# A change to a kernel

A Trainium2 kernel in raw Bass. Each change is traced through the code before it is run; then its result is given, and at the end why.

## The inputs

From the reference program:

~~~python
kernel_name = 'mk_adj_preln_d2_adj_512_130db9'
_drawn_inputs = setup_inputs
def setup_inputs(seed: int = 0):
    np.random.seed(seed)
    _w = jnp.asarray
    def _rec_inputs():
        import jax
        import jax.numpy as jnp
        _gk = jax.random.key(seed)
        x = 7.22e-05 + 1 * jax.random.normal(jax.random.fold_in(_gk, 1), (64, 256, 512), jnp.float32)
        _a = jax.random.bernoulli(jax.random.fold_in(_gk, 2), 0.125, (64, 256, 256))
        _a = jnp.logical_or(_a, jnp.swapaxes(_a, -1, -2))
        _a = jnp.logical_or(_a, jnp.eye(256, dtype=bool))
        _af = _a.astype(jnp.float32)
        _af = _af * jax.random.uniform(jax.random.fold_in(_gk, 3), (64, 256, 256), jnp.float32, 0.05, 1)
        adj = _af
        return x, adj
    x, adj = _rec_inputs()
    def _L0_gnn_setup():
        import jax, jax.numpy as jnp
        import numpy as np
        B, N, D = (8, 2048, 512)
        key = jax.random.key(seed)
        ks = jax.random.split(key, 8)
        scale = 0.5 / np.sqrt(D)
        x = jax.random.normal(ks[0], (B, N, D), dtype=jnp.float32)
        adj = jax.random.uniform(ks[1], (B, N, N), dtype=jnp.float32)
        Wq_w = jax.random.normal(ks[2], (D, D), dtype=jnp.float32) * scale
        Wk_w = jax.random.normal(ks[3], (D, D), dtype=jnp.float32) * scale
        Wv_w = jax.random.normal(ks[4], (D, D), dtype=jnp.float32) * scale
        Wq_b = jnp.zeros((D,), dtype=jnp.float32)
        Wk_b = jnp.zeros((D,), dtype=jnp.float32)
        Wv_b = jnp.zeros((D,), dtype=jnp.float32)
        return {'x': x, 'adj': adj, 'Wq_w': Wq_w, 'Wq_b': Wq_b, 'Wk_w': Wk_w, 'Wk_b': Wk_b, 'Wv_w': Wv_w, 'Wv_b': Wv_b}
    _L0_gnn_all = _L0_gnn_setup()
    _L0_gnn_in = {k: v for k, v in _L0_gnn_all.items() if k in ('Wq_w', 'Wq_b', 'Wk_w', 'Wk_b', 'Wv_w', 'Wv_b', )}
    del _L0_gnn_all
    def _L1_gnn_setup():
        import jax, jax.numpy as jnp
        import numpy as np
        EPS = 1e-06
        key = jax.random.key(seed)
        k1, k2, k3 = jax.random.split(key, 3)
        B, N, F, O = (8, 4096, 512, 512)
        x = jax.random.normal(k1, (B, N, F), dtype=jnp.float32)
        adj = jax.random.uniform(k2, (B, N, N), dtype=jnp.float32)
        W = jax.random.normal(k3, (O, 2 * F), dtype=jnp.float32) * (1.0 / np.sqrt(2 * F))
        return {'x': x, 'adj': adj, 'W': W}
    _L1_gnn_all = _L1_gnn_setup()
    _L1_gnn_in = {k: v for k, v in _L1_gnn_all.items() if k in ('W', )}
    del _L1_gnn_all
    return {
        "x": x,
        "adj": adj,
        "L0_gnn_Wq_w": _L0_gnn_in["Wq_w"],
        "L0_gnn_Wq_b": _L0_gnn_in["Wq_b"],
        "L0_gnn_Wk_w": _L0_gnn_in["Wk_w"],
        "L0_gnn_Wk_b": _L0_gnn_in["Wk_b"],
        "L0_gnn_Wv_w": _L0_gnn_in["Wv_w"],
        "L0_gnn_Wv_b": _L0_gnn_in["Wv_b"],
        "L1_gnn_W": _L1_gnn_in["W"],
    }
def setup_inputs(seed=0):
    import zlib
    import numpy as np
    out = dict(_drawn_inputs(seed))
    spreads = {'L0_gnn_Wq_b': (0.0, 0.1), 'L0_gnn_Wk_b': (0.0, 0.1), 'L0_gnn_Wv_b': (0.0, 0.1)}
    factors = {}
    for name, (base, spread) in spreads.items():
        noise = np.random.default_rng([zlib.crc32(name.encode()), seed]).standard_normal(out[name].shape)
        drawn = base * np.exp(spread * noise) if base else spread * noise
        out[name] = jnp.asarray(drawn.astype(out[name].dtype))
    for name, factor in factors.items():
        out[name] = (out[name] * factor).astype(out[name].dtype)
    return out
~~~

## The kernel

This version passes the check below. Parts that the changes do not touch are left out, as marked.

~~~python
from contextlib import ExitStack
import concourse.bass as bass
from concourse import mybir
F32 = mybir.dt.float32
F32R = mybir.dt.float32r
I32 = mybir.dt.int32
ALU = mybir.AluOpType
ACT = mybir.ActivationFunctionType
AX_X = mybir.AxisListType.X
P = 128
LN_EPS = 1e-5
DEG_EPS = 1e-6
Q = 32
L0_BANK, L1_BANK, TR_BANK = 0, 4, 6
KP_BANK = (7, 4, 5, 6)
def gnn_layers(nc, x, x_t, adj, adj_t, wq, bq, wk, bk, wv_t, bv, w1_t, out):
    graphs, nodes, dim = x.shape
    G = 2
    PAIRS = graphs // G
    NT = nodes // P
    T = G * NT
    DT = dim // P
    N = T * P
# ... lines 24 to 28 left out
    turned_d = nc.dram_tensor("turned_store", (2, G, P // Q, Q, P // Q, DT * NT * Q), F32, kind="Internal").ap()
    with ExitStack() as ctx:
        def sb(name, shape, dt=F32):
            return ctx.enter_context(nc.sbuf_tensor(name, shape, dt))
        def sem(name):
            return ctx.enter_context(nc.semaphore(name))
        n_h, n_l = sb("n_h", [P, DT, dim], F32R), sb("n_l", [P, DT, dim], F32R)
        wv_h, wv_l = sb("wv_h", [P, DT, dim], F32R), sb("wv_l", [P, DT, dim], F32R)
        wa_h, wa_l = sb("wa_h", [P, DT, dim], F32R), sb("wa_l", [P, DT, dim], F32R)
        wb_h, wb_l = sb("wb_h", [P, DT, dim], F32R), sb("wb_l", [P, DT, dim], F32R)
        hT_h, hT_l = sb("hT_h", [P, DT, N], F32R), sb("hT_l", [P, DT, N], F32R)
        gT_h, gT_l = sb("gT_h", [P, DT, N], F32R), sb("gT_l", [P, DT, N], F32R)
        kz_h, kz_l = sb("kz_h", [P, 4, 512], F32R), sb("kz_l", [P, 4, 512], F32R)
        v_h, v_l = sb("v_h", [P, T, dim], F32R), sb("v_l", [P, T, dim], F32R)
        w_h, w_l = sb("w_h", [P, G, NT, nodes], F32R), sb("w_l", [P, G, NT, nodes], F32R)
        at_h, at_l = sb("at_h", [P, T, nodes], F32R), sb("at_l", [P, T, nodes], F32R)
        x_in = sb("x_in", [P, T, dim])
        xb = sb("xb", [P, T, dim])
        x1 = sb("x1", [P, T, dim])
        h = sb("h", [P, T, dim])
        y = sb("y", [P, dim])
        adjT = sb("adjT", [P, T, nodes])
        sum_h, sum_l = sb("sum_h", [P, G, nodes], F32R), sb("sum_l", [P, G, nodes], F32R)
        w = sb("w", [P, G, NT, nodes])
        adj_in = w[:, :, :, :].rearrange("p g t n -> p (g t) n")
        wb_parts = w[:, :, :, :].rearrange("p g t n -> p g (t n)")
        blocks = sb("blocks", [P, Q // 8, DT, NT, Q])
        turned = sb("turned", [P, G, P // Q, DT, NT, Q])
        blocks_w = blocks[:, :, :, :, :].rearrange("p j c t b -> p (j c t b)").rearrange("p (t o) -> p t o", o=dim)
        turned_w = turned[:, :, :, :, :, :].rearrange("p g i c t b -> p (g i c t b)").rearrange("p (t o) -> p t o", o=dim)
        weight_pieces = [((wv_h, wv_l), slice(0, DT), wv_t, turned_w),
                         ((wa_h, wa_l), slice(0, 2), w1_t[0:dim], blocks_w),
                         ((wa_h, wa_l), slice(2, DT), w1_t[0:dim], wb_parts),
                         ((wb_h, wb_l), slice(0, DT), w1_t[dim:2 * dim], x1[:, :, :])]
        PIECES = len(weight_pieces)
        ident = sb("ident", [P, P])
        diagonal = sb("diagonal", [P, P], I32)
        ones = sb("ones", [P, 2], F32R)
        minus_half = sb("minus_half", [P, NT])
        bv_b = sb("bv_b", [P, dim])
        u_b = sb("u_b", [P, dim])
        bq_c, bk_c = sb("bq_c", [P, DT]), sb("bk_c", [P, DT])
        kp_bias = sb("kp_bias", [P, DT])
        bqk = sb("bqk", [P, 1])
# ... lines 73 to 81 left out
        bank = [ctx.enter_context(nc.psum_tensor(f"bank{b}", [P, 512], F32)) for b in range(8)]
# ... lines 83 to 94 left out
        h_moved, g_moved = [sem(f"h_moved{g}") for g in range(G)], [sem(f"g_moved{g}") for g in range(G)]
        out_stored = [sem(f"out_stored{t}") for t in range(T)]
        stats_done = [sem(f"stats_done{n}") for n in range(2)]
        aggr_done = [sem(f"aggr_done{n}") for n in range(2)]
        moments_done = [sem(f"moments_done{n}") for n in range(2)]
        rstd_done = [sem(f"rstd_done{n}") for n in range(2)]
        shift_done = [sem(f"shift_done{n}") for n in range(2)]
        h_done = [sem(f"h_done{n}") for n in range(2)]
        key_bias_done, xb_done = sem("key_bias_done"), sem("xb_done")
        deg_done = sem("deg_done")
        first_psum, first_high, first_split = sem("first_psum"), sem("first_high"), sem("first_split")
        last_psum, last_high, last_split = sem("last_psum"), sem("last_high"), sem("last_split")
        hT_high, hT_split = sem("hT_high"), sem("hT_split")
        gT_high, gT_split = sem("gT_high"), sem("gT_split")
        at_high, at_split = sem("at_high"), sem("at_split")
        kp_psum, kp_high, kp_split = sem("kp_psum"), sem("kp_high"), sem("kp_split")
        v_psum, v_high, v_split = sem("v_psum"), sem("v_high"), sem("v_split")
        z_psum, z_high, z_split = sem("z_psum"), sem("z_high"), sem("z_split")
        score_psum, exp_done = sem("score_psum"), sem("exp_done")
        w_done, w_high, w_split, w_summed = sem("w_done"), sem("w_high"), sem("w_split"), sem("w_summed")
        sum_taken = sem("sum_taken")
        sum_high, sum_split = sem("sum_high"), sem("sum_split")
        sum_psum, sum_inv_done = sem("sum_psum"), sem("sum_inv_done")
        av_psum, x1_done = sem("av_psum"), sem("x1_done")
        ha_psum, ha_copied = sem("ha_psum"), sem("ha_copied")
        az_psum, y_done, x2_done = sem("az_psum"), sem("y_done"), sem("x2_done")
        def steps(engine, step):
            step(0, layer1=False)
            step(1)
            with engine.Fori(2, PAIRS - 1) as i:
                step(i)
            step(PAIRS - 1, more=False)
            step(PAIRS, layer0=False, more=False)
        def turned_tile(t):
            return turned[:, t // NT, :, :, t % NT, :].rearrange("p i c b -> p c i b")
        def by_blocks(transposed, t):
            return transposed[:, :, t * P:(t + 1) * P].rearrange("p c (i b) -> p c i b", b=Q)
        def split_w(engine, i, g):
            engine.wait_ge(w_high, G * i + g + 1)
            engine.tensor_tensor(w_l[:, g], w[:, g], w_h[:, g].bitcast(F32), ALU.subtract).then_inc(w_split, 1)
            engine.wait_ge(w_split, G * i + g + 1)
            engine.tensor_tensor(w[:, g, 0, :], w[:, g, 0, :], w[:, g, 1, :], ALU.add).then_inc(w_summed, 1)
        block = ctx.enter_context(nc.Block())
        @block.sync
        def _(sp):
            def load_x(i):
                sp.dma_start(x_in[:, :, :], x_d[i]).then_inc(x_loaded, 16)
            def load_adjT(i):
                sp.dma_start(adjT[:, :, :], adjT_d[i]).then_inc(adjT_loaded, 16)
            def store_blocks(k, g, blocks_done, count, stored):
                sp.wait_ge(blocks_done, count)
                sp.dma_start(turned_d[k, g].rearrange("i a j n -> (i a) (j n)"),
                             blocks[:, :, :, :, :].rearrange("p j c t b -> p (j c t b)")).then_inc(stored[g], 16)
            def load_turned(k, g, stored, count, moved):
                sp.wait_ge(stored[g], 16 * count)
                for jj in range(P // Q):
                    sp.dma_start(turned[jj * Q:(jj + 1) * Q, g].rearrange("a i c t b -> a i (c t b)"),
                                 turned_d[k, g, :, :, jj].rearrange("i a n -> a i n")).then_inc(moved[g], 16)
            for o in range(DT):
                rows = slice(o * P, (o + 1) * P)
                sp.dma_start(x1[:, o, :], wq[rows]).then_inc(wqk_loaded[o], 16)
                sp.dma_start(xb[:, o, :], wk[rows]).then_inc(wqk_loaded[o], 16)
            sp.dma_start(bq_c[:, :], bq.rearrange("(t p) -> p t", p=P),
                         allow_slow_non_contiguous=True).then_inc(bias_loaded, 16)
            sp.dma_start(bk_c[:, :], bk.rearrange("(t p) -> p t", p=P),
                         allow_slow_non_contiguous=True).then_inc(bias_loaded, 16)
            load_x(0)
            sp.dma_start(bv_b[:, :], bv.rearrange("(a d) -> a d", a=1).to_broadcast([P, dim])).then_inc(bv_loaded, 16)
            load_adjT(0)
            def load_weight(n):
                _, tiles, src, place = weight_pieces[n]
                sp.dma_start(place, src.rearrange("(t p) o -> p t o", p=P)[:, tiles, :]).then_inc(weight_loaded[n], 16)
# ... lines 167 to 171 left out
            load_weight(2)
            def step(i, layer0=True, layer1=True, more=True):
                j = i - 1
                if layer1 and more:
                    sp.wait_ge(xb_done, T * (i + 1))
                    load_x(i + 1)
                if layer0 and layer1:
                    store_blocks(1, 0, g_turned, T * j + NT, g_stored)
                    load_turned(1, 0, g_stored, j + 1, g_moved)
# ... lines 181 to 184 left out
                if more:
# ... lines 186 to 188 left out
                    load_turned(0, 1, h_stored, i + 1, h_moved)
                if layer0:
                    sp.wait_ge(sum_split, i + 1)
                    sp.dma_start(adj_in, adj_d[i]).then_inc(adj_loaded, 16)
                if layer1:
                    for t in range(T):
                        sp.wait_ge(x2_done, T * j + t + 1)
                        sp.dma_start(out_d[j, t], (x1 if layer0 else x_in)[:, t, :]).then_inc(out_stored[t], 16)
                if more:
                    sp.wait_ge(at_split, i + 1)
# ... lines 199 to 203 left out
        def _(pool):
            pool.memset(minus_half[:, :], -0.5).then_inc(consts, 1)
            pool.memset(y[:, :], 1.0).then_inc(consts, 1)
            pool.memset(ident[:, :], 0.0).then_inc(ident_zero, 1)
            pool.wait_ge(ident_zero, 1)
            pool.affine_select(out=ident[:, :], in_=ident[:, :], compare_op=ALU.not_equal, fill=1.0,
                               base=0, pattern=[[-1, P]], channel_multiplier=1).then_inc(ident_done, 1)
            pool.wait_ge(ident_done, 1)
            pool.tensor_scalar(diagonal[:, :], ident[:, :], -1.0, None, ALU.mult).then_inc(diagonal_done, 1)
            def scale_and_shift(n, i, graphs=range(G)):
                for g in graphs:
                    tiles = slice(NT * g, NT * g + NT)
                    pool.wait_ge(moments_done[n], 2 * (G * i + g + 1))
                    pool.tensor_tensor(rs[n][:, 0, tiles], var_eps[n][:, tiles], minus_half[:, :],
                                       ALU.pow).then_inc(rstd_done[n], 1)
                    pool.wait_ge(rstd_done[n], 2 * (G * i + g) + 1)
                    pool.tensor_tensor(half_rstd[n][:, tiles], rs[n][:, 0, tiles], minus_half[:, :],
                                       ALU.mult).then_inc(rstd_done[n], 1)
                    pool.wait_ge(rstd_done[n], 2 * (G * i + g) + 2)
                    pool.tensor_tensor(rs[n][:, 1, tiles], mean_sum[n][:, tiles], half_rstd[n][:, tiles],
                                       ALU.mult).then_inc(shift_done[n], 1)
            def add_bv(i, t):
                if t == 0:
                    pool.wait_ge(x_loaded, 16 * (i + 1))
                pool.tensor_tensor(xb[:, t, :], x_in[:, t, :], bv_b[:, :], ALU.add).then_inc(xb_done, 1)
            def low_tile(dst, high, t, high_done, count, done):
                pool.wait_ge(high_done, count)
                pool.tensor_tensor(by_blocks(dst, t), turned_tile(t), by_blocks(high, t).bitcast(F32),
                                   ALU.subtract).then_inc(done, 1)
            def low_gT(j, t):
                low_tile(gT_l, gT_h, t, gT_high, T * j + t + 1, gT_split)
            def low_hT(i, t):
                low_tile(hT_l, hT_h, t, hT_high, T * (i - 1) + t + 1, hT_split)
            pool.wait_ge(consts, 2)
            pool.tensor_copy(ones[:, :], y[:, 0:2]).then_inc(consts, 1)
            scale_and_shift(0, 0)
            pool.wait_ge(bv_loaded, 16)
            pool.wait_ge(setup_psum, DT + 1)
            def step(i, layer0=True, layer1=True, more=True):
                j = i - 1
                if not layer0:
                    return
                if layer1:
                    for t in range(T):
                        pool.wait_ge(x1_done, T * j + t + 1)
                        add_bv(i, t)
                        if t > 0:
                            scale_and_shift(1, j, range(t - 1, min(t, G)))
                else:
                    for t in range(T):
                        add_bv(0, t)
                    scale_and_shift(0, 1)
                if layer1:
                    low_gT(j, 0)
                    low_gT(j, 1)
                    split_w(pool, i, 0)
                    low_gT(j, 2)
                    low_gT(j, 3)
                if layer1 and more:
                    scale_and_shift(0, i + 1)
                if layer1:
                    split_w(pool, i, 1)
                pool.wait_ge(sum_high, i + 1)
                pool.tensor_tensor(sum_l[:, :, :], w[:, :, 0, :], sum_h[:, :, :].bitcast(F32),
                                   ALU.subtract).then_inc(sum_split, 1)
                if more:
                    for t in range(T if layer1 else NT):
                        low_hT(i + 1, t)
                else:
                    scale_and_shift(1, i)
                pool.wait_ge(at_high, i + 1)
                pool.tensor_tensor(at_l[:, :, :], adjT[:, :, :], at_h[:, :, :].bitcast(F32),
                                   ALU.subtract).then_inc(at_split, 1)
            steps(pool, step)
        @block.tensor
        def _(pe):
            def product(dst, terms, start=True, stop=True):
                for n, (lh, ll, rh, rl) in enumerate(terms):
                    first, last = start and n == 0, stop and n == len(terms) - 1
                    pe.matmul(dst, lh, rh, start=first, stop=False)
                    pe.matmul(dst, lh, rl, start=False, stop=False)
                    mm = pe.matmul(dst, ll, rh, start=False, stop=last)
                return mm
            def turn_h(dst, tile):
                for t in range(T):
                    mm = pe.transpose(dst[:, t * P:(t + 1) * P], h[:, t, tile * P:(tile + 1) * P], ident[:, :])
                return mm
            def turn_first(dt):
                if dt == 0:
                    pe.wait_ge(h_done[0], T)
                if dt >= 2:
                    pe.wait_ge(first_split, dt - 1)
                turn_h(bank[TR_BANK + dt % 2], dt).then_inc(first_psum, 1)
            for o in range(DT):
                pe.wait_ge(wqk_loaded[o], 32)
                for t in range(DT):
                    mm = pe.matmul(bank[t][:, :], xb[:, o, t * P:(t + 1) * P], x1[:, o, :],
                                   start=(o == 0), stop=(o == DT - 1))
                    if o == DT - 1:
                        mm.then_inc(setup_psum, 1)
            pe.wait_ge(ident_done, 1)
            turn_first(0)
# ... lines 306 to 308 left out
            ones_f = y[:, 0:P]
            pe.matmul(bank[5][:, :], ones_f, wb_parts[:, 0, :], start=True, stop=True).then_inc(setup_psum, 1)
            turn_first(2)
            turn_first(3)
            for t in range(DT):
                pe.matmul(bank[4][:, t:t + 1], wb_parts[:, 1, t * P:(t + 1) * P], ones_f[:, 0:1], start=True, stop=True)
            pe.matmul(bank[4][:, DT:DT + 1], ones_f, sums[:, 0:1], start=True, stop=True).then_inc(setup_psum, 1)
            pe.wait_ge(n_split, DT)
            def step(i, layer0=True, layer1=True, more=True):
                j = i - 1
                first = isinstance(i, int) and i == 1
                g_h, g_l = (gT_h, gT_l) if layer0 else (hT_h, hT_l)
                def kp(dt):
                    if dt == 0:
# ... lines 323 to 339 left out
                def turn_last(dt):
                    if dt == 0:
                        pe.wait_ge(h_done[1], T * PAIRS)
                        pe.wait_ge(sum_inv_done, PAIRS)
                    if dt >= 2:
                        pe.wait_ge(last_split, dt - 1)
                    turn_h(bank[TR_BANK + dt % 2], dt).then_inc(last_psum, 1)
                def scores(g):
                    queries = slice(g * nodes, (g + 1) * nodes)
                    for kt in range(NT):
# ... lines 350 to 353 left out
                        if g == 0 and kt == 0:
                            if layer1:
                                pe.wait_ge(x1_done, T * (j + 1))
                            pe.wait_ge(kp_split, DT * i + DT - 1)
                            product(dst, terms[:-1], stop=False)
                            pe.wait_ge(kp_split, DT * (i + 1))
                            product(dst, terms[-1:], start=False)
                        else:
                            mm = product(dst, terms)
                    mm.then_inc(score_psum, 1)
                def project(dst, src_h, src_l, t, m_h, m_l):
                    rows = slice(t * P, (t + 1) * P)
                    return product(dst, [(src_h[:, c, rows], src_l[:, c, rows], m_h[:, c, :], m_l[:, c, :])
                                         for c in range(DT)])
                def z(t):
                    if layer0:
                        pe.wait_ge(gT_split, T * j + t + 1)
                    elif t == 0:
                        pe.wait_ge(last_split, DT)
                    if t == 0 and first:
                        pe.wait_ge(weight_split, PIECES)
                    if t >= 2:
                        pe.wait_ge(z_split, T * j + t - 1)
                    elif not first:
                        pe.wait_ge((ha_copied, y_done)[t], T * j)
                    project(bank[L1_BANK + t % 2][:, :], g_h, g_l, t, wb_h, wb_l).then_inc(z_psum, 1)
                def v(t):
                    if t == 0:
                        pe.wait_ge(*((x1_done, T * j + 1) if layer1 else (weight_split, 1)))
                    if t >= 2:
                        pe.wait_ge(exp_done, NT * (G * i + t - 1))
                    project(bank[L0_BANK + (t + 2) % 4][:, :], hT_h, hT_l, t, wv_h, wv_l).then_inc(v_psum, 1)
                def layer1_products(t):
                    g, it = divmod(t, NT)
                    if t == 0:
                        pe.wait_ge(z_split, T * j + 3)
                    else:
                        pe.wait_ge(ha_copied, T * j + t)
                    project(bank[L1_BANK][:, :], g_h, g_l, t, wa_h, wa_l).then_inc(ha_psum, 1)
                    if t == 0:
                        pe.wait_ge(z_split, T * (j + 1))
                        pe.wait_ge(at_split, j + 1)
                    else:
                        pe.wait_ge(y_done, T * j + t)
                    rows = slice(it * P, (it + 1) * P)
                    tiles = range(NT * g, NT * (g + 1))
                    product(bank[L1_BANK + 1][:, :],
                            [(at_h[:, c, rows], at_l[:, c, rows], kz_h[:, c, :], kz_l[:, c, :]) for c in tiles]
                            ).then_inc(az_psum, 1)
                def sums():
                    pe.wait_ge(sum_split, i + 1)
                    if not layer1:
                        pe.wait_ge(consts, 3)
                    pe.wait_ge(kp_split, DT * (i + 1))
                    every, all_ones = bank[TR_BANK][:, :], ones[:, 0:1].to_broadcast([P, P])
                    pe.matmul(every, all_ones, sum_h[:, :, :].rearrange("p g n -> p (g n)"), start=True, stop=False)
                    mm = pe.matmul(every, all_ones, sum_l[:, :, :].rearrange("p g n -> p (g n)"), start=False, stop=True)
                    mm.then_inc(sum_psum, 1)
                def av(t):
                    g, qt = divmod(t, NT)
                    if qt == 0:
                        pe.wait_ge(v_split, T * i + NT * (g + 1))
                        pe.wait_ge(w_split, G * i + g + 1)
                    cols = slice(qt * P, (qt + 1) * P)
                    product(bank[L0_BANK + (t + 2) % 4][:, :],
                            [(w_h[:, g, c, cols], w_l[:, g, c, cols], v_h[:, NT * g + c, :], v_l[:, NT * g + c, :])
                             for c in range(NT)]).then_inc(av_psum, 1)
                if layer0:
                    for dt in range(DT):
                        kp(dt)
                    v(0)
                    scores(0)
                    scores(1)
                    for t in range(1, T):
                        v(t)
                if layer1:
                    for t in range(T):
                        z(t)
                if layer1 and more:
                    for t in range(T):
                        layer1_products(t)
                        if t == 1:
                            sums()
                if layer0:
                    if not (layer1 and more):
                        sums()
                    for t in range(T):
                        av(t)
                if not more:
                    layer1_products(0)
                    layer1_products(1)
                    if layer0:
                        turn_last(0)
                        turn_last(1)
                    layer1_products(2)
                    if layer0:
                        turn_last(2)
                        turn_last(3)
# ... lines 452 to 454 left out
        def _(act):
            def high(dst, src, full, count, done):
                act.wait_ge(full, count)
                nc.scalar.activation(dst, src, ACT.Copy).then_inc(done, 1)
            def relu_norm(n, src, i, t):
                if t % NT == 0:
                    act.wait_ge(shift_done[n], G * i + t // NT + 1)
                nc.scalar.activation(h[:, t, :], src[:, t, :], ACT.Relu, bias=rs[n][:, 1, t:t + 1],
                                     scale=rs[n][:, 0, t:t + 1]).then_inc(h_done[n], 1)
            def high_hT(i, t):
                if t == 0:
                    act.wait_ge(v_psum, T * i)
                if t % NT == 0:
                    act.wait_ge(h_moved[t // NT], 64 * i)
                nc.scalar.activation(by_blocks(hT_h, t), turned_tile(t), ACT.Copy).then_inc(hT_high, 1)
            for t in range(T):
                relu_norm(0, x_in, 0, t)
# ... lines 472 to 475 left out
            def high_weight(n):
                (hi, _), tiles, _, place = weight_pieces[n]
                act.wait_ge(weight_loaded[n], 16)
                nc.scalar.activation(hi[:, tiles, :], place, ACT.Copy).then_inc(weight_high, 1)
            high_weight(0)
            high_weight(1)
            def step(i, layer0=True, layer1=True, more=True):
                j = i - 1
                first = isinstance(i, int) and i == 1
                def high_kp(dt):
                    if dt == 0 and not layer1:
                        act.wait_ge(bias_columns_done, 2)
                    act.wait_ge(kp_psum, DT * i + dt + 1)
                    nc.scalar.activation(kz_h[:, dt, :], bank[KP_BANK[dt]][:, :], ACT.Identity,
                                         bias=kp_bias[:, dt:dt + 1]).then_inc(kp_high, 1)
                def high_gT(t):
                    if t % NT == 0:
                        act.wait_ge(g_moved[t // NT], 64 * (j + 1))
                    nc.scalar.activation(by_blocks(gT_h, t), turned_tile(t), ACT.Copy).then_inc(gT_high, 1)
                def high_last(dt):
                    high(hT_h[:, dt, :], bank[TR_BANK + dt % 2][:, :], last_psum, dt + 1, last_high)
                def copy_ha(t):
                    act.wait_ge(ha_psum, T * j + t + 1)
                    if not (first and t == 0):
                        act.wait_ge(x2_done, T * j + t)
                    nc.scalar.activation(y[:, :], bank[L1_BANK][:, :], ACT.Copy).then_inc(ha_copied, 1)
                def exp(g):
                    if g == 0:
                        act.wait_ge(key_bias_done, T * (i + 1))
                        if layer1:
                            act.wait_ge(deg_done, 3 * j + 1)
                    act.wait_ge(score_psum, G * i + g + 1)
                    for kt in range(NT):
                        nc.scalar.activation(w[:, g, kt, :], bank[L0_BANK + g][:, kt * nodes:(kt + 1) * nodes], ACT.Exp,
                                             bias=key_bias[:, NT * g + kt:NT * g + kt + 1]).then_inc(exp_done, 1)
                def high_z(t):
                    high(kz_h[:, t, :], bank[L1_BANK + t % 2][:, :], z_psum, T * j + t + 1, z_high)
                def high_v(t):
                    high(v_h[:, t, :], bank[L0_BANK + (t + 2) % 4][:, :], v_psum, T * i + t + 1, v_high)
                def high_w(g):
                    act.wait_ge(w_done, G * i + g + 1)
                    nc.scalar.activation(w_h[:, g], w[:, g], ACT.Copy).then_inc(w_high, 1)
                def high_sum():
                    act.wait_ge(w_summed, G * (i + 1))
                    nc.scalar.activation(sum_h[:, :, :], w[:, :, 0, :], ACT.Copy).then_inc(sum_high, 1)
                def next_h(t):
                    if t == 0:
                        act.wait_ge(*((g_turned, T * (j + 1)) if layer1 else (key_bias_done, T)))
                    relu_norm(0, x_in, i + 1, t)
                if not layer1:
                    for dt in range(DT - 1):
                        high_kp(dt)
                    next_h(0)
                    next_h(1)
                    high_kp(DT - 1)
                    next_h(2)
                    next_h(3)
                    high_weight(2)
                    high_v(0)
                    act.wait_ge(weight_split, 3)
                    exp(0)
                    exp(1)
                    high_w(0)
                    high_w(1)
                    high_v(1)
                    high_weight(3)
                    high_sum()
                    high_v(2)
                    high_v(3)
                    for t in range(T):
                        high_hT(1, t)
                elif layer0:
                    high_kp(0)
                    if layer1:
                        act.wait_ge(key_bias_done, T * (i + 1))
                        relu_norm(1, x1, j, 0)
                        relu_norm(1, x1, j, 1)
                    high_kp(1)
                    if layer1:
                        relu_norm(1, x1, j, 2)
                        relu_norm(1, x1, j, 3)
                    high_kp(2)
                    high_kp(3)
                    high_v(0)
                    exp(0)
                    if layer1:
                        high_gT(0)
                        high_gT(1)
                    exp(1)
                    high_w(0)
                    if layer1:
                        high_gT(2)
                        high_gT(3)
                    high_w(1)
                    for t in range(1, T):
                        high_v(t)
                if layer1:
                    high_z(0)
                    if more:
                        next_h(0)
                        next_h(1)
                    high_z(1)
                    if more:
                        next_h(2)
                        next_h(3)
                    high_z(2)
                    if layer0:
                        high_sum()
                    high_z(3)
                if layer1 and more:
                    for g in range(G):
                        copy_ha(g)
                        high_hT(i + 1, NT * g)
                        high_hT(i + 1, NT * g + 1)
                    copy_ha(2)
                    copy_ha(3)
                elif layer0 and not more:
                    copy_ha(0)
                    for t in range(T):
                        relu_norm(1, x_in, i, t)
                    copy_ha(1)
                    high_last(0)
                    high_last(1)
                    copy_ha(2)
                    high_last(2)
                    high_last(3)
                    copy_ha(3)
                elif layer1:
                    for t in range(T):
                        copy_ha(t)
                if layer0:
                    act.wait_ge(adjT_loaded, 16 * (i + 1))
                    if layer1:
                        act.wait_ge(az_psum, T * (j + 1))
                    nc.scalar.activation(at_h[:, :, :], adjT[:, :, :], ACT.Copy).then_inc(at_high, 1)
            steps(act, step)
        @block.vector
        def _(dve):
            def low(dst, src, high_part, high_done, count, done):
                dve.wait_ge(high_done, count)
                nc.vector.tensor_tensor(dst, src, high_part.bitcast(F32), ALU.subtract).then_inc(done, 1)
            def turn(t, done):
                nc.vector.transpose(blocks[:, :, :, t % NT, :].rearrange("p j c b -> p c j b"),
                                    h[:, t, :].rearrange("p (c j b) -> p c j b", c=DT, b=Q)).then_inc(done, 1)
            def turn_h(i, g):
                dve.wait_ge(h_done[0], T * i + NT * (g + 1))
                if g:
                    dve.wait_ge(h_stored[0], 16 * i)
                for t in range(NT * g, NT * (g + 1)):
                    turn(t, h_turned)
            def turn_g(j, g):
                dve.wait_ge(h_done[1], T * j + NT * (g + 1))
                if g:
                    dve.wait_ge(g_stored[0], 16 * (j + 1))
                for t in range(NT * g, NT * (g + 1)):
                    turn(t, g_turned)
            def tile_stats(n, src, t):
                nc.vector.bn_stats(stats[n][:, t, :], src[:, t, :]).then_inc(stats_done[n], 1)
            def moments(n, i, g):
                tiles = slice(NT * g, NT * g + NT)
                dve.wait_ge(stats_done[n], T * i + NT * (g + 1))
                nc.vector.tensor_tensor(mean_sum[n][:, tiles], stats[n][:, tiles, 1], stats[n][:, tiles, 4],
                                        ALU.add).then_inc(moments_done[n], 1)
                for t in range(NT * g, NT * g + NT):
                    nc.vector.bn_aggr(mean_var[n][:, t, :], stats[n][:, t, :]).then_inc(aggr_done[n], 1)
                dve.wait_ge(aggr_done[n], T * i + NT * (g + 1))
                nc.vector.tensor_scalar(var_eps[n][:, tiles], mean_var[n][:, tiles, 1], LN_EPS, None,
                                        ALU.add).then_inc(moments_done[n], 1)
            def layer0_stats(i, g):
                dve.wait_ge(x_loaded, 16 * (i + 1))
                for t in range(NT * g, NT * (g + 1)):
                    tile_stats(0, x_in, t)
                moments(0, i, g)
            def degrees(i):
                dve.wait_ge(adj_loaded, 16 * (i + 1))
                nc.vector.tensor_reduce(deg[:, :], adj_in, AX_X, ALU.add).then_inc(deg_done, 1)
                dve.wait_ge(deg_done, 3 * i + 1)
                nc.vector.tensor_scalar(deg[:, :], deg[:, :], DEG_EPS, None, ALU.max).then_inc(deg_done, 1)
                dve.wait_ge(deg_done, 3 * i + 2)
                nc.vector.reciprocal(deg_inv[:, :], deg[:, :]).then_inc(deg_done, 1)
            def key_bias_of(i, t, ahead=True):
                if t % NT == 0:
                    dve.wait_ge(h_done[0], T * i + t + NT)
                if ahead and t == 0:
                    dve.wait_ge(exp_done, T * i)
                nc.vector.tensor_tensor_reduce(h[:, t, :], h[:, t, :], u_b[:, :], 1.0, bqk[:, 0:1],
                                               ALU.mult, ALU.add, key_bias[:, t:t + 1]).then_inc(key_bias_done, 1)
            for g in range(G):
                layer0_stats(0, g)
            dve.wait_ge(bias_loaded, 32)
            for o in range(DT):
                dve.wait_ge(wqk_loaded[o], 32)
                for k, (rows, bias) in enumerate(((xb, bq_c), (x1, bk_c))):
# ... lines 669 to 671 left out
                    else:
                        dve.wait_ge(parts_done, 2 * o - 1 + k)
                        nc.vector.scalar_tensor_tensor(out=wb_parts[:, k, :], in0=rows[:, o, :], scalar=bias[:, o:o + 1],
                                                       in1=wb_parts[:, k, :], op0=ALU.mult,
                                                       op1=ALU.add).then_inc(parts_done, 1)
            nc.vector.tensor_tensor_reduce(sum_inv[:, :], bq_c[:, :], bk_c[:, :], 1.0, 0.0, ALU.mult, ALU.add,
                                           sums[:, 0:1]).then_inc(parts_done, 1)
# ... lines 679 to 685 left out
            def low_weight(n):
                (hi, lo), tiles, _, place = weight_pieces[n]
                low(lo[:, tiles, :], place, hi[:, tiles, :], weight_high, n + 1, weight_split)
# ... lines 689 to 695 left out
            def step(i, layer0=True, layer1=True, more=True):
                j = i - 1
                first = isinstance(i, int) and i == 1
                def low_kp(dt):
                    dve.wait_ge(kp_high, DT * i + dt + 1)
                    nc.vector.scalar_tensor_tensor(out=kz_l[:, dt, :], in0=bank[KP_BANK[dt]][:, :],
                                                   scalar=kp_bias[:, dt:dt + 1], in1=kz_h[:, dt, :].bitcast(F32),
                                                   op0=ALU.add, op1=ALU.subtract).then_inc(kp_split, 1)
                def low_last(dt):
                    low(hT_l[:, dt, :], bank[TR_BANK + dt % 2][:, :], hT_h[:, dt, :], last_high, dt + 1, last_split)
                def low_hT(i, t):
                    dve.wait_ge(hT_high, T * (i - 1) + t + 1)
                    nc.vector.tensor_tensor(by_blocks(hT_l, t), turned_tile(t), by_blocks(hT_h, t).bitcast(F32),
                                            ALU.subtract).then_inc(hT_split, 1)
                def weigh(g):
                    if g == 0:
                        dve.wait_ge(adjT_loaded, 16 * (i + 1))
                    dve.wait_ge(exp_done, T * i + NT * (g + 1))
                    nc.vector.tensor_tensor(w[:, g], w[:, g], adjT[:, NT * g:NT * (g + 1), :], ALU.mult).then_inc(w_done, 1)
                def low_z(t):
                    low(kz_l[:, t, :], bank[L1_BANK + t % 2][:, :], kz_h[:, t, :], z_high, T * j + t + 1, z_split)
                def low_v(t):
                    low(v_l[:, t, :], bank[L0_BANK + (t + 2) % 4][:, :], v_h[:, t, :], v_high, T * i + t + 1, v_split)
                def layer1_result(t):
                    dve.wait_ge(az_psum, T * j + t + 1)
                    dve.wait_ge(ha_copied, T * j + t + 1)
                    nc.vector.scalar_tensor_tensor(out=y[:, :], in0=bank[L1_BANK + 1][:, :],
                                                   scalar=deg_inv[:, t:t + 1], in1=y[:, :],
                                                   op0=ALU.mult, op1=ALU.add).then_inc(y_done, 1)
                    dve.wait_ge(y_done, T * j + t + 1)
                    place = (x1 if layer0 else x_in)[:, t, :]
                    nc.vector.scalar_tensor_tensor(out=place, in0=y[:, :], scalar=0.0, in1=place,
                                                   op0=ALU.max, op1=ALU.add).then_inc(x2_done, 1)
                def layer0_result(t):
                    dst = x1 if more else x_in
                    dve.wait_ge(xb_done, T * i + t + 1)
                    dve.wait_ge(av_psum, T * i + t + 1)
                    if layer1 and more:
                        dve.wait_ge(out_stored[t], 16 * (j + 1))
                    nc.vector.scalar_tensor_tensor(out=dst[:, t, :], in0=bank[L0_BANK + (t + 2) % 4][:, :],
                                                   scalar=sum_inv[:, t:t + 1], in1=xb[:, t, :],
                                                   op0=ALU.mult, op1=ALU.add).then_inc(x1_done, 1)
                def layer1_stats(t):
                    dve.wait_ge(x1_done, T * i + t + 1)
                    tile_stats(1, x1 if more else x_in, t)
                def sum_inverses():
                    dve.wait_ge(key_bias_done, T * (i + 1) + 1 if more else T * (i + 1))
                    dve.wait_ge(sum_psum, i + 1)
                    own = h[:, 0, :].rearrange("p (t n) -> p t n", t=T)
                    every = bank[TR_BANK][:, :].rearrange("p (t n) -> p t n", t=T)
                    mask = diagonal[:, :].rearrange("p (a n) -> p a n", a=1).to_broadcast([P, T, P])
                    nc.vector.tensor_tensor(own.bitcast(I32), every.bitcast(I32), mask,
                                            ALU.bitwise_and).then_inc(sum_taken, 1)
                    dve.wait_ge(sum_taken, 2 * i + 1)
                    nc.vector.tensor_reduce(sums[:, :], own, AX_X, ALU.add).then_inc(sum_taken, 1)
                    dve.wait_ge(sum_taken, 2 * i + 2)
                    nc.vector.reciprocal(sum_inv[:, :], sums[:, :]).then_inc(sum_inv_done, 1)
                    dve.wait_ge(sum_inv_done, i + 1)
                if not layer1:
                    for t in range(T):
                        key_bias_of(0, t, ahead=False)
                    for g in range(G):
                        layer0_stats(1, g)
                    for dt in range(DT):
                        low_kp(dt)
                    dve.wait_ge(weight_split, 2)
                    turn_h(1, 0)
                    low_weight(2)
                    low_v(0)
                    turn_h(1, 1)
                    for g in range(G):
                        weigh(g)
                    for g in range(G):
                        split_w(dve, 0, g)
                    low_v(1)
                    low_weight(3)
                    low_v(2)
                    key_bias_of(1, 0)
                    low_v(3)
                    key_bias_of(1, 1)
                    sum_inverses()
                    low_hT(1, 2)
                    low_hT(1, 3)
                    key_bias_of(1, 2)
                    key_bias_of(1, 3)
                elif layer0:
                    low_kp(0)
                    degrees(j)
                    low_kp(1)
                    dve.wait_ge(h_stored[1], 16 * i)
                    dve.wait_ge(hT_split, T * i)
                    turn_g(j, 0)
                    low_kp(2)
                    low_kp(3)
                    turn_g(j, 1)
                    low_v(0)
# ... lines 792 to 800 left out
                if layer1:
# ... lines 802 to 810 left out
                    low_z(3)
                    if not layer0:
                        degrees(j)
                    if more:
                        key_bias_of(i + 1, 0)
                    dve.wait_ge(deg_done, 3 * (j + 1))
                if more and layer1:
                    for t in range(T):
# ... lines 819 to 821 left out
                        if t > 0:
                            key_bias_of(i + 1, t)
                if layer0:
                    if not more:
                        sum_inverses()
# ... lines 827 to 848 left out
_OUT = (64, 256, 512)
def kernel(**inputs):
# ... lines 851 to 862 left out
    args = [nc.dram_tensor(name, a.shape, F32, kind="ExternalInput").ap() for name, a in arrays.items()]
    out = nc.dram_tensor("out", _OUT, F32, kind="ExternalOutput").ap()
# ... lines 865 to 868 left out
~~~

## The check

Each version is built for the chip and then run in the instruction-level simulator with its race detector on. The run must end, and the outputs must be finite and agree with the reference within bounds. A version can fail by a data race, a semaphore race, a deadlock, NaN or inf, wrong values, a read of memory that it has not written, or a refusal by the build. The simulator fills memory that was never written with NaN and refuses most reads of bytes that still belong to an earlier tile.

## Change 1, to the kernel above

~~~diff
--- before.py
+++ after.py
@@ -48,7 +48,8 @@
         h = sb("h", [P, T, dim])
         y = sb("y", [P, dim])
         adjT = sb("adjT", [P, T, nodes])
-        sum_h, sum_l = sb("sum_h", [P, G, nodes], F32R), sb("sum_l", [P, G, nodes], F32R)
+        sum_parts = sb("sum_parts", [P, G, nodes], F32R)
+        HALF = P // 2
         w = sb("w", [P, G, NT, nodes])
         adj_in = w[:, :, :, :].rearrange("p g t n -> p (g t) n")
         wb_parts = w[:, :, :, :].rearrange("p g t n -> p g (t n)")
@@ -113,6 +114,7 @@
         score_psum, exp_done = sem("score_psum"), sem("exp_done")
         w_done, w_high, w_split, w_summed = sem("w_done"), sem("w_high"), sem("w_split"), sem("w_summed")
         sum_taken = sem("sum_taken")
+        sum_moved, sum_folded = sem("sum_moved"), sem("sum_folded")
         sum_high, sum_split = sem("sum_high"), sem("sum_split")
         sum_psum, sum_inv_done = sem("sum_psum"), sem("sum_inv_done")
         av_psum, x1_done = sem("av_psum"), sem("x1_done")
@@ -134,6 +136,10 @@
             engine.tensor_tensor(w_l[:, g], w[:, g], w_h[:, g].bitcast(F32), ALU.subtract).then_inc(w_split, 1)
             engine.wait_ge(w_split, G * i + g + 1)
             engine.tensor_tensor(w[:, g, 0, :], w[:, g, 0, :], w[:, g, 1, :], ALU.add).then_inc(w_summed, 1)
+        def fold_sums(engine, i):
+            engine.wait_ge(sum_moved, i + 1)
+            engine.tensor_tensor(w[0:HALF, :, 0, :], w[0:HALF, :, 0, :], w[0:HALF, :, 1, :],
+                                 ALU.add).then_inc(sum_folded, 1)
         block = ctx.enter_context(nc.Block())
         @block.sync
         def _(sp):
@@ -263,9 +269,12 @@
                     scale_and_shift(0, i + 1)
                 if layer1:
                     split_w(pool, i, 1)
+                if layer1:
+                    fold_sums(pool, i)
                 pool.wait_ge(sum_high, i + 1)
-                pool.tensor_tensor(sum_l[:, :, :], w[:, :, 0, :], sum_h[:, :, :].bitcast(F32),
+                pool.tensor_tensor(sum_parts[HALF:P, :, :], w[0:HALF, :, 0, :], sum_parts[0:HALF, :, :].bitcast(F32),
                                    ALU.subtract).then_inc(sum_split, 1)
+                pool.wait_ge(sum_split, i + 1)
                 if more:
                     for t in range(T if layer1 else NT):
                         low_hT(i + 1, t)
@@ -406,8 +415,7 @@
                         pe.wait_ge(consts, 3)
                     pe.wait_ge(kp_split, DT * (i + 1))
                     every, all_ones = bank[TR_BANK][:, :], ones[:, 0:1].to_broadcast([P, P])
-                    pe.matmul(every, all_ones, sum_h[:, :, :].rearrange("p g n -> p (g n)"), start=True, stop=False)
-                    mm = pe.matmul(every, all_ones, sum_l[:, :, :].rearrange("p g n -> p (g n)"), start=False, stop=True)
+                    mm = pe.matmul(every, all_ones, sum_parts[:, :, :].rearrange("p g n -> p (g n)"), start=True, stop=True)
                     mm.then_inc(sum_psum, 1)
                 def av(t):
                     g, qt = divmod(t, NT)
@@ -516,8 +524,11 @@
                     act.wait_ge(w_done, G * i + g + 1)
                     nc.scalar.activation(w_h[:, g], w[:, g], ACT.Copy).then_inc(w_high, 1)
                 def high_sum():
+                    act.wait_ge(sum_folded, i + 1)
+                    nc.scalar.activation(sum_parts[0:HALF, :, :], w[0:HALF, :, 0, :], ACT.Copy).then_inc(sum_high, 1)
+                def move_sum():
                     act.wait_ge(w_summed, G * (i + 1))
-                    nc.scalar.activation(sum_h[:, :, :], w[:, :, 0, :], ACT.Copy).then_inc(sum_high, 1)
+                    nc.scalar.activation(w[0:HALF, :, 1, :], w[HALF:P, :, 0, :], ACT.Copy).then_inc(sum_moved, 1)
                 def next_h(t):
                     if t == 0:
                         act.wait_ge(*((g_turned, T * (j + 1)) if layer1 else (key_bias_done, T)))
@@ -538,6 +549,7 @@
                     high_w(0)
                     high_w(1)
                     high_v(1)
+                    move_sum()
                     high_weight(3)
                     high_sum()
                     high_v(2)
@@ -580,8 +592,10 @@
                         next_h(3)
                     high_z(2)
                     if layer0:
+                        move_sum()
+                    high_z(3)
+                    if layer0:
                         high_sum()
-                    high_z(3)
                 if layer1 and more:
                     for g in range(G):
                         copy_ha(g)
@@ -767,6 +781,7 @@
                         weigh(g)
                     for g in range(G):
                         split_w(dve, 0, g)
+                    fold_sums(dve, 0)
                     low_v(1)
                     low_weight(3)
                     low_v(2)
~~~

### Trace

1. The diff, in order.
 - `sum_h, sum_l` (two `[P, G, nodes]` F32R buffers) become one `sum_parts` of the same shape, with `HALF` = 64.
 - New semaphores `sum_moved` and `sum_folded`.
 - New `fold_sums`: `w[0:64,:,0,:] += w[0:64,:,1,:]` after `sum_moved >= i+1`, incrementing `sum_folded`.
 - Pool: a fold in steps with `layer1`. The low part now goes to `sum_parts[64:128]` from inputs at partitions 0 to 63, and a self-wait on `sum_split` follows.
 - PE: two matmuls in `sums` become one over all 128 partitions.
 - ACT: `high_sum` waits on `sum_folded` and writes `sum_parts[0:64]`. New `move_sum` copies `w[64:128,:,0,:]` to `w[0:64,:,1,:]` after `w_summed >= G*(i+1)`.
 - ACT order, step 0: `move_sum` after `high_v(1)`. Later steps: `move_sum` in the old place of `high_sum`, and `high_sum` after `high_z(3)`.
 - DVE step 0: `fold_sums(dve, 0)` after the two `split_w`.

2. Arithmetic. After `split_w`, `w[p,g,0,n]` holds the sum of both key tiles on each of 128 partitions. The move brings partitions 64..127 under `w[0:64,g,1,n]`, and the fold leaves 64 rows whose total equals the old 128-row total. `sum_parts[0:64]` is the rounded high part and `sum_parts[64:128]` the residue. The matmul with `all_ones` `[P, P]` adds 64 highs and 64 lows per column, broadcast to every output row. That is the old sum. `start=True, stop=True` on one 512-column fp32 output fits one bank. `ones` is unchanged, and `sum_parts` is 2*256 = 512 columns. The values match up to rounding.

3. Is all of `sum_parts` written before PE reads it? The low half is written by Pool and counted by `sum_split`. The high half is written by ACT and counted by `sum_high`, which Pool waits for before its subtract. PE waits `sum_split >= i+1`, so both halves have landed.

4. Can the move overwrite `w[0:64,:,1,:]` while something still reads it? After `weigh`, the readers of tile 1 are `high_w` (ACT), the `w_l` subtract, and the tile add. `split_w` waits `w_high`, then `w_split`, then increments `w_summed` on the add. `move_sum` waits `w_summed >= G*(i+1)`: 2 in step 0, 4 in step 1, 64 in step 31. That count means both graphs' adds are complete, and each add stands behind its own subtract and `high_w`. No reader is left. The move's source, `w[64:128,:,0,:]`, was written by those same adds. Its destination differs from its source both in partition and in tile index, so no overlap arises.

5. Can the fold race the move? It writes `w[0:64,:,0,:]`, while the move reads partitions 64..127 of tile 0; these are disjoint. The fold reads the moved bytes after `sum_moved >= i+1`. Its other input was written by the split adds, perhaps by the same engine just before. VectorE's pipeline does not make that safe by itself, and the Trainium skill's GPSIMD page says consecutive Pool instructions do not order the Q7 cores. Here `w_summed` to ACT to `sum_moved` forms a completion chain between the adds and the fold, so the ordering holds on either engine.

6. Later users of `w`. SP reloads `adj_in` (the bytes of `w`) after `sum_split >= i+1`. The Pool subtract reads `w[0:64,:,0,:]` and is what increments `sum_split`. It stands behind `sum_high`, which is behind `sum_folded`, `sum_moved` and `w_summed`. So the move, the fold, ACT's read and the subtract are all finished before the DMA. The next `exp` writes wait on `deg_done`, behind that load.

7. Reuse of `sum_parts` in the next step. ACT writes `sum_parts[0:64]` of step i+1 after `exp`, which waited `score_psum` of step i+1. PE issues `scores` of step i+1 after `sums` of step i, and matmuls complete in program order per the skill's TensorE page. The old read is therefore over. Pool's write to partitions 64..127 follows ACT's `sum_high`, so it inherits the order.

8. Semaphore counts. `sum_moved` has only ACT as producer. `sum_folded` has DVE for count 1, then Pool. Could Pool's increment of step 1 satisfy ACT's wait for 1? Pool needs `sum_moved >= 2`, which ACT issues only after its own step-0 `high_sum` has passed `sum_folded >= 1`. So the two producers are ordered. The `w_summed` hand-over has the same shape: Pool's step-1 add needs ACT's step-1 `high_w`, after ACT's step-0 wait. Pool's self-wait on `sum_split` counts only Pool's increments.

9. Step 0 deadlock. DVE blocks in `fold_sums(dve, 0)` until ACT passes `high_v(1)` and `move_sum`. `high_v(1)` needs `v_psum >= 2`; PE issues `v(0)`, `scores(0)`, `scores(1)`, `v(1)`, and `v(1)` takes bank 3 with no wait, since waits come for t == 0 and t >= 2. `move_sum` needs `w_summed >= 2`, incremented by DVE just before the fold. So DVE is released. ACT then does `high_weight(3)`, waiting on `weight_loaded[3]`; the issue of that load is in lines left out. `high_sum` follows that wait as it did before, and the fold does not depend on it. Pool's wait for `sum_high >= 1` then closes. With `layer1` false Pool does no fold, so exactly one fold runs in step 0.

10. Steady deadlock, for example i = 1, i = 15, i = 30. ACT: `high_z(2)`, `move_sum`, `high_z(3)`, `high_sum`. `move_sum` has the wait that `high_sum` had at that place, so it can be met as before. `high_z(3)` needs `z(3)`, needing `gT_split >= T*j+4` (Pool `low_gT(j,3)` precedes `split_w(pool, i, 1)`) and `z_split >= T*j+2` from DVE's `low_z(1)`, which ACT's `high_z(1)` has already fed. It needs nothing from Pool's fold. Pool at the fold waits on `sum_moved`, already issued. Then `high_sum` passes, Pool subtracts, and PE's `sums` after `layer1_products(1)` is fed. `layer1_products(1)` needs `copy_ha(0)` and its result, after `high_sum` on ACT, and nothing before `high_sum` waits on those. Some DVE lines here (792 to 810) are left out.

11. Last steps. At i = 31 with `more=False`, Pool skips `scale_and_shift(0, ...)`, splits and folds. ACT takes the same `high_z` sequence, with `layer0` true. PE runs `sums()` after the z products and before `av`. `scale_and_shift(1, i)` on Pool comes after the subtract and its self-wait; of Pool's increments `sums` needs only `sum_split`. In step 32 `layer0` is false: Pool returns and ACT skips both functions. Balanced at 32 moves and 32 folds.

12. Operand legality. `move_sum` reads from partition 64 and writes at 0; the Pool subtract has both inputs at 0 and its output at 64. The fold's inputs both start at 0, so the hazard for two VectorE inputs in different quadrants is absent. Each operand carries its own start address, and the skill's model tracks input and output quadrants separately. The skill does not show a Pool elementwise output on other partitions than its inputs, and says core k works on its own 16; that is the one residual doubt. Starts at 0 and 64 with 64 partitions stay inside the array. F32R outputs come from ACT and Pool, as `w_h` and `w_l` do.

13. Names and space. No printed line still uses `sum_h` or `sum_l`; lines left out cannot be searched. SBUF falls by 2 KiB per partition. Two semaphores are added.

14. Weighing. No printed chain breaks. The riskiest new access is ACT's write over `w[0:64,:,1,:]`, closed by `act.wait_ge(w_summed, G * (i + 1))`; next is Pool's partition-shifted output, a legality question rather than an ordering one. The forecast is that the version builds, ends and agrees with the reference.

Verdict before the run: it passes the check (chance of passing: 85 in 100).

### Result

The version passed the check. It also gave the right result on a Trainium2 chip.

## Why change 1 passed

A near version failed with a data race:

~~~text
RaceCondition: Serialization hazard (Pool instruction with Q7 core 0 writing SBUF partitions 64-79 then Pool instruction with Q7 core 4 writing SBUF partitions 64-79): the earlier instruction is Pool instruction #28 and engine Pool is only synchronized with Pool instructions through #27 when the current instruction issues; two Q7 cores both reading, or both writing, the same 16 SBUF partitions at the same time can corrupt data and hang the Pool engine (seen on trn2 hardware). Make the Pool engine wait for the earlier instruction's completion before it issues the current one.
Earlier instruction:
[cut]
~~~

From that version to this one:

~~~diff
--- before.py
+++ after.py
@@ -275,4 +275,5 @@
                 pool.tensor_tensor(sum_parts[HALF:P, :, :], w[0:HALF, :, 0, :], sum_parts[0:HALF, :, :].bitcast(F32),
                                    ALU.subtract).then_inc(sum_split, 1)
+                pool.wait_ge(sum_split, i + 1)
                 if more:
                     for t in range(T if layer1 else NT):
~~~

The place most easily broken is Pool's shifted subtract. It reads `w[0:HALF, :, 0, :]` and writes `sum_parts[HALF:P, :, :]`, so Q7 cores 0 to 3, counted from each operand's start partition, write partitions 64 to 127. Core 0 writes 64-79. The next Pool compute instruction, `low_hT(i + 1, 0)` or, with `more=False`, `scale_and_shift(1, i)`, then `at_l`, covers 128 partitions, and its core 4 writes 64-79. Consecutive Pool instructions do not hold the cores together (GPSIMD page), so two cores could write the same 16 partitions at once, although the buffers differ.

The line `pool.wait_ge(sum_split, i + 1)` makes Pool wait for the subtract's own completion, since the subtract increments `sum_split`. The near version lacks exactly this line. Its message names core 0 and then core 4 on 64-79, with Pool synchronized only through #27 when #28 is the earlier instruction. #28 is the subtract, the only Pool instruction printed whose output starts at partition 64; the later one is likely `low_hT(1, 0)` in step 0.

The hazard before the subtract is closed too: `pool.wait_ge(sum_high, i + 1)` follows ACT's wait on `sum_folded`, which in later steps is incremented by Pool's fold, the Pool instruction just before. In step 0 the Pool work just in front is `scale_and_shift(0, 1)`; ACT's `next_h` waits for its `shift_done[0]` before `high_sum` increments `sum_high`. The earlier `add_bv` comes before `scale_and_shift(0, 1)` on Pool, and the message has Pool synchronized through #27, just before the subtract. The rule that decides comes from the message.

The trace in hindsight. The forecast was right. Step 11 mentions the self-wait and the order of Pool's work, and step 8 that it counts only Pool's increments, but neither says what the wait prevents. Step 12 left a Pool output on other partitions than its inputs as a residual doubt; the result settles that it builds and runs. Step 14 is false in calling that output "a legality question rather than an ordering one": the near version shows that without the self-wait it is an ordering fault. The actual risk, two Q7 cores on the same 16 partitions, was not tested. Steps 4, 5, 6 and 8 recount correctly: `w_summed` 2, 4 and 64 for i = 0, 1 and 31. Step 12 says that the hazard of two VectorE inputs in different quadrants is absent from the fold, which holds. Steps 9, 10 and 13 touched left-out lines.

To carry over. When a Pool compute instruction's output starts at another partition than a neighbouring Pool instruction's output and the two write the same 16 SBUF partitions, check that Pool waits for the earlier instruction's completion before it issues the later one, even where the two touch different buffers.
